# A change to a kernel

A Trainium2 kernel in Tile for eight cores. Each change is traced through the code before it is run; then its result is given, and at the end why.

## The inputs

From the reference program:

~~~python
kernel_name = 'mk_conv_preact_d1_conv_nchw384_9683d1'
_drawn_inputs = setup_float32
def setup_float32(seed: int = 0):
    np.random.seed(seed)
    _w = jnp.asarray
    def _rec_inputs():
        import jax
        import jax.numpy as jnp
        _gk = jax.random.key(0)
        x = -0.0002221 + 1 * jax.random.normal(jax.random.fold_in(_gk, 1), (16, 384, 64, 64), jnp.float32)
        return x
    x = _rec_inputs()
    def _L0_conv_setup():
        import jax, jax.numpy as jnp
        import numpy as np
        DIM = 384
        HEAD_DIM = 32
        NUM_HEADS = DIM // HEAD_DIM
        DOWN = 2
        EPS = 1e-12
        def conv1x1(x, w, b):
            y = jnp.einsum('oc,bchw->bohw', w, x)
            if b is not None:
                y = y + b[None, :, None, None]
            return y
        key = jax.random.key(0)
        ks = jax.random.split(key, 7)
        s = 1.0 / np.sqrt(DIM)
        x = jax.random.normal(ks[0], (16, DIM, 64, 64), dtype=jnp.float32)
        qk_w = jax.random.normal(ks[1], (2 * DIM, DIM), dtype=jnp.float32) * s
        qk_b = jax.random.normal(ks[2], (2 * DIM,), dtype=jnp.float32) * 0.02
        v_w = jax.random.normal(ks[3], (DIM, DIM), dtype=jnp.float32) * s
        v_b = jax.random.normal(ks[4], (DIM,), dtype=jnp.float32) * 0.02
        proj_w = jax.random.normal(ks[5], (DIM, DIM), dtype=jnp.float32) * s
        proj_b = jax.random.normal(ks[6], (DIM,), dtype=jnp.float32) * 0.02
        temperature = jnp.ones((NUM_HEADS, 1, 1), dtype=jnp.float32)
        return {'x': x, 'qk_w': qk_w, 'qk_b': qk_b, 'v_w': v_w, 'v_b': v_b, 'proj_w': proj_w, 'proj_b': proj_b, 'temperature': temperature}
    _L0_conv_all = _L0_conv_setup()
    _L0_conv_in = {k: v for k, v in _L0_conv_all.items() if k in ('qk_w', 'qk_b', 'v_w', 'v_b', 'proj_w', 'proj_b', 'temperature', )}
    del _L0_conv_all
    return {
        "x": x,
        "L0_conv_qk_w": _L0_conv_in["qk_w"],
        "L0_conv_qk_b": _L0_conv_in["qk_b"],
        "L0_conv_v_w": _L0_conv_in["v_w"],
        "L0_conv_v_b": _L0_conv_in["v_b"],
        "L0_conv_proj_w": _L0_conv_in["proj_w"],
        "L0_conv_proj_b": _L0_conv_in["proj_b"],
        "L0_conv_temperature": _L0_conv_in["temperature"],
    }
def setup_float32(seed=0):
    import zlib
    import numpy as np
    out = dict(_drawn_inputs(seed))
    spreads = {'L0_conv_temperature': (1.0, 0.6)}
    factors = {'L0_conv_qk_w': 36.521, 'L0_conv_qk_b': 64.0, 'L0_conv_v_b': 22.959}
    for name, (base, spread) in spreads.items():
        noise = np.random.default_rng([zlib.crc32(name.encode()), seed]).standard_normal(out[name].shape)
        drawn = base * np.exp(spread * noise) if base else spread * noise
        out[name] = jnp.asarray(drawn.astype(out[name].dtype))
    for name, factor in factors.items():
        out[name] = (out[name] * factor).astype(out[name].dtype)
    return out
def setup_inputs():
    return {k: jnp.asarray(v).astype(jnp.bfloat16) for k, v in setup_float32(0).items()}
~~~

## The kernel

This version passes the check below. Parts that the changes do not touch are left out, as marked.

~~~python
from concourse import bass, mybir
from concourse.libnrt import ArmIdentity, PhysicalAddress
from concourse.replica_groups import get_dma_mask_from_physical
BF = mybir.dt.bfloat16
F32 = mybir.dt.float32
ALU = mybir.AluOpType
AF = mybir.ActivationFunctionType
AX = mybir.AxisListType
ET = mybir.EngineType
C = 384
KC = 3
UPX = 1024
NU = 4
NB = 2
NPIX = 4096
NDS = 1024
NS = 8
FLOOR = (1e-12 / 32.0) ** 2
def input_shard_spec():
    return {"x": (("core_a", "core_b", "hbm"), None, None, None)}
def _arm_table():
    table = {}
    for k in range(512):
        arm = ArmIdentity(k, n=512)
        table[(arm.node_id_4, arm.logical)] = arm.pa
    return table
def kernel(tc, ins, outs):
# ... lines 28 to 32 left out
    p_w, p_b = ins["L0_conv_proj_w"], ins["L0_conv_proj_b"]
    temp = ins["L0_conv_temperature"]
    phys = _arm_table()
    xv = x.rearrange("b (k p) h w -> b p k (h w)", p=128)
    ov = out.rearrange("b (k p) h w -> b p k (h w)", p=128)
# ... lines 38 to 43 left out
    ):
        recv = [
            [rp.tile([128, 2, KC, 512], BF, name=f"recv_{s}_{j}") for j in range(2)]
            for s in range(1, 8)
        ]
        def ps(name, tag, shape=(128, 512), dt=F32):
            return psp.tile(list(shape), dt, name=name, tag=tag, bufs=1)
# ... lines 51 to 54 left out
        ) as cc:
# ... lines 56 to 58 left out
            first_tile = pp.tile([128, 2, KC, 256], BF, name="x_first")
            for b in range(NB):
# ... lines 61 to 63 left out
                for j, n in enumerate(cuts):
# ... lines 65 to 67 left out
                    else:
                        t = pp.tile([128, n // h, KC, h], BF, name=f"x_{b}_{j}")[:]
# ... lines 70 to 72 left out
            def halves(b):
                out_ = []
                for t, px, n in pieces[b]:
                    h = min(n, 512)
                    out_ += [(t[:, j], px + j * h, h) for j in range(n // h)]
                return out_
            wqk = pp.tile([128, 6, C], BF, name="wqk")
            wv = pp.tile([128, KC, C], BF, name="wv")
            pw = pp.tile([128, KC, C], BF, name="pw")
            bcol = pp.tile([128, 2 * KC], BF, name="bcol")
            vbc = pp.tile([128, KC], BF, name="vbc")
            pbc = pp.tile([128, KC], BF, name="pbc")
            tcol = pp.tile([128, KC], BF, name="tcol")
            def load_x(b):
                for ap, px, n in sorted(halves(b), key=lambda h: (h[2] == 256, h[1])):
                    nc.sync.dma_start(out=ap, in_=xv[b][:, :, px : px + n])
# ... lines 89 to 97 left out
            nc.sync.dma_start(out=pw[:], in_=p_w.rearrange("(t p) c -> p t c", p=128))
            nc.sync.dma_start(out=wv[:], in_=v_w.rearrange("(t p) c -> p t c", p=128))
            nc.sync.dma_start(out=vbc[:], in_=v_b.rearrange("(k p) -> p k", p=128))
            nc.sync.dma_start(out=pbc[:], in_=p_b.rearrange("(k p) -> p k", p=128))
            load_x(1)
            ident = pp.tile([128, 128], BF, name="ident")
            indt = pp.tile([128, KC, 32], F32, name="indt")
            indTt = pp.tile([128, C], BF, name="indTt")
            gst = [pp.tile([128, 2, 2], BF, name=f"gs{b}") for b in range(NB)]
            first_y = pp.tile([128, 2, KC, 256], BF, name="y_first")
            ones = pp.tile([128, 512], BF, name="ones")
            avg = pp.tile([128, 2, 128], BF, name="avg")
            eights = pp.tile([128, 1], BF, name="eights")
            xT = pp.tile([128, 2 * NU, 400], BF, name="xT")
            adiag = pp.tile([128, KC, 128], BF, name="adiag")
            wqkT = [pp.tile([128, KC, C], BF, name=f"ws{q}") for q in range(2)]
            T01 = [pp.tile([128, KC, NS], F32, name=f"T{b}") for b in range(NB)]
            T2s = [pp.tile([128, KC, 2, 2], F32, name=f"TT{b}") for b in range(NB)]
            tkd = pp.tile([128, KC, 128], BF, name="tkd")
            tqr = pp.tile([128, 128], BF, name="tqr")
            tcm = pp.tile([128, KC + 1, 2 * KC], BF, name="tcm")
            pTs = pp.tile([128, KC, C], BF, name="pTs")
            mask = pp.tile([128, 4, 32], F32, name="mask")
            indb = pp.tile([128, KC, 32], BF, name="indb")
            onesf = pp.tile([128, 1], F32, name="onesf")
# ... lines 123 to 127 left out
            for b in range(NB):
                nc.vector.memset(T01[b][:], 0.0)
                nc.vector.memset(T2s[b][:], 0.0)
                nc.vector.memset(gst[b][:], 0.0)
            nc.vector.memset(xT[:, :, C : C + 1], 1.0)
            nc.vector.memset(mask[:], 0.0)
            for g in range(4):
# ... lines 135 to 143 left out
            tcs = pp.tile([128, KC], F32, name="tcs")
            def make_indicators():
                nc.gpsimd.memset(indt[:], 1.0 / (12 * NPIX))
                nc.gpsimd.affine_select(
                    out=indt[:], in_=indt[:], compare_op=ALU.is_ge, fill=0.0,
                    base=0, pattern=[[128, KC], [-12, 32]], channel_multiplier=1,
                )
                nc.gpsimd.affine_select(
                    out=indt[:], in_=indt[:], compare_op=ALU.is_ge, fill=0.0,
                    base=11, pattern=[[-128, KC], [12, 32]], channel_multiplier=-1,
                )
                nc.gpsimd.tensor_scalar(indb[:], indt[:], 12.0 * NPIX, None, ALU.mult)
            pbf = pp.tile([128, KC], F32, name="pbf")
            def make_indicators_t():
                nc.gpsimd.memset(indTt[:], 1.0)
                nc.gpsimd.affine_select(
                    out=indTt[:], in_=indTt[:], compare_op=ALU.is_ge, fill=0.0,
                    base=0, pattern=[[1, C]], channel_multiplier=-12,
                )
                nc.gpsimd.affine_select(
                    out=indTt[:], in_=indTt[:], compare_op=ALU.is_ge, fill=0.0,
                    base=11, pattern=[[-1, C]], channel_multiplier=12,
                )
            def warm(n, tag, cols=512):
                t = ps("warm", tag)
                for _ in range(n):
                    nc.tensor.matmul(
                        t[:, 0:cols], lhsT=ones[:, 0:128], rhs=ones[:, 0:cols], start=True, stop=True
                    )
            def copy(eng, out_, in_):
                if eng is nc.scalar:
                    nc.scalar.copy(out_, in_)
                else:
                    eng.tensor_copy(out_, in_)
            def batch(b):
                first = b == 0
                sml = nc.gpsimd if first else nc.vector
                V = nc.vector
# ... lines 182 to 186 left out
                G = [ps(f"G{k}", f"A{k}") for k in range(KC)]
                rows = [
                    wp.tile([128, KC, 256], BF, name=f"rows{i}", tag="rows", bufs=3)
# ... lines 190 to 193 left out
                sqp = ps("sqp", "D1")
                proc = [*range(1, 2 * NU), 0] if first else [*range(2 * NU)]
                def square_tt(eng, i, ks, piece=None):
                    tag = "sq" if eng is nc.gpsimd else "sqv"
                    junk = wp.tile([128, len(ks), 512], BF, name=tag, tag=tag, bufs=3 if eng is nc.gpsimd else 2)
                    for j, (ap, off, n) in enumerate(spans[proc[i]]):
                        if piece not in (None, j):
                            continue
                        src, dst = ap[:, ks[0] : ks[-1] + 1, :], junk[:, :, off : off + n]
                        eng.tensor_tensor(dst, src, src, ALU.mult)
                        for d, k in enumerate(ks):
                            sqs.setdefault(i, []).extend(
                                (junk[:, d, off + m : off + m + 128], k) for m in range(0, n, 128)
                            )
                def square_act(i, k, piece=None):
                    junk = wp.tile([128, 512], BF, name="junka", tag="junka", bufs=1)
                    for j, (ap, off, n) in enumerate(spans[proc[i]]):
                        if piece in (None, j):
                            nc.scalar.activation(
                                junk[:, off : off + n], ap[:, k, :], AF.Square,
                                accum_out=T2[:, k, 0, 1:2] if piece == 0 else T[:, k, i + j : i + j + 1],
                            )
                def square_sum(i):
                    n = len(sqs[i])
                    for j, (sq, k) in enumerate(sqs[i]):
                        nc.tensor.matmul(
                            sqp[:, 0:32], lhsT=sq, rhs=indb[:, k, :],
                            start=(i == 0 and j == 0), stop=(i == last and j == n - 1), skip_group_check=True,
                        )
                def row_add(i, piece=None):
                    for j, (ap, off, n) in enumerate(spans[proc[i]]):
                        if piece not in (None, j):
                            continue
                        rv = ap.rearrange("p k (r a w) -> p k r a w", a=2, w=64)
                        dst = rows[i][:, :, off // 2 : (off + n) // 2].rearrange("p k (r w) -> p k r w", w=64)
                        V.tensor_tensor(dst, rv[:, :, :, 0], rv[:, :, :, 1], ALU.add)
                def fold(src, lo, n, dst, at):
                    h = n // 2
                    V.tensor_tensor(
                        dst[:, :, at : at + h], src[:, :, lo : lo + h], src[:, :, lo + h : lo + n], ALU.add
                    )
                def transp_shift(i):
                    tp = tps[i] = ps(f"tp{i}", ("B0", "B1", "D0")[i % 3])
                    nc.tensor.matmul(
                        tp[:, 0:C], lhsT=avg[:, 1], rhs=arow[:], start=True, stop=False, skip_group_check=True
                    )
                def transp(i):
                    if i < last:
                        tps[i] = ps(f"tp{i}", ("B0", "B1", "D0")[i % 3])
                    tp = tps[i]
                    for k in range(KC):
                        v = rows[i][:, k, :].rearrange("p (w e) -> p e w", e=2)
                        for j in range(2):
                            nc.tensor.matmul(
                                tp[:, k * 128 : (k + 1) * 128], lhsT=v[:, j], rhs=ident[:],
                                start=(j == 0 and i < last), stop=(j == 1), skip_group_check=i == last,
                            )
                def gram(i, cols=True, ks=range(KC)):
                    st, sp = i == 0, i >= 2 * NU - 2
                    skip = i == 2 * NU - 1
                    for k in ks:
                        nc.tensor.matmul(
                            G[k][:, k * 128 : C], lhsT=xT[:, i, k * 128 : (k + 1) * 128],
                            rhs=xT[:, i, k * 128 : C], start=st, stop=sp, skip_group_check=skip,
                        )
                        if cols:
                            col_sum(i, k)
                def col_sum(i, k):
                    nc.tensor.matmul(
                        sqp[:, 32 + k : 33 + k], lhsT=xT[:, i, k * 128 : (k + 1) * 128],
                        rhs=xT[:, i, C : C + 1],
                        start=(i == 0 and k == 0 and not first), stop=(i >= last - 1 and k == KC - 1),
                        skip_group_check=True,
                    )
                wT = [None] * KC
                def w_transpose(k, os=range(6)):
                    if wT[k] is None:
                        wT[k] = ps(f"wT{k}", ("B0", "B1", "D0")[k], (128, 2 * C), BF)
                    for o in os:
                        nc.tensor.transpose(
                            wT[k][:, o * 128 : (o + 1) * 128], wqk[:, o, k * 128 : (k + 1) * 128], ident[:]
                        )
                f64 = wp.tile([128, KC, 128], BF, name="f64", tag="f64", bufs=1)
                f32 = wp.tile([128, KC, 64], BF, name="f32", tag="f32", bufs=1)
                arow = wp.tile([128, C], BF, name="arow", tag="arow", bufs=1)
                a8 = wp.tile([128, KC], F32, name="a8", tag="a8", bufs=2)
                a7 = wp.tile([128, KC], F32, name="a7", tag="a7", bufs=2)
                def shifted(i):
                    V.tensor_tensor(xT[:, i, 0:C], tps[i][:, 0:C], arow[:], ALU.subtract)
                for i in range(last):
# ... lines 284 to 302 left out
                    elif i > 1:
# ... lines 304 to 317 left out
                        if i == 4:
                            V.tensor_copy(a8[:], ac[:, 0:KC])
                            sml.tensor_scalar(a7[:], a8[:], 0.875, None, ALU.mult)
                i, r7 = last, rows[last]
                if first:
                    row_add(i, 0)
# ... lines 324 to 331 left out
                    gram(i - 1, ks=(1, 2))
                    square_sum(i - 1)
                    square_tt(nc.gpsimd, i, [2], 1)
                    square_tt(V, i, [0], 1)
                    fold(r7, 0, 256, f64, 0)
# ... lines 337 to 354 left out
                if first:
                    make_indicators_t()
                    nc.gpsimd.tensor_scalar(tcs[:], tcol[:], float(2**30), None, ALU.mult)
                    nc.gpsimd.tensor_copy(pbf[:], pbc[:])
                    sqc = wp.tile([128, 32], F32, name="sqc", tag="sqc", bufs=1)
                    V.tensor_copy(sqc[:], sqp[:, 0:32])
                copy(nc.scalar if first else V, xT[:, last, 0:C], tps[last][:, 0:C])
                w_transpose(0, range(KC, 2 * KC))
                gram(last, False)
                wraw = wp.tile([128, C], BF, name="wraw", tag="wraw", bufs=1)
                nc.scalar.copy(wraw[:], wT[0][:, C : 2 * C])
                sc = wp.tile([128, KC], F32, name="sc", tag="sc", bufs=2)
                ssh = wp.tile([128, KC], F32, name="ssh", tag="ssh", bufs=2)
                sml.tensor_tensor(sc[:], T2[:, :, 0, 0], T2[:, :, 1, 0], ALU.add)
                sml.tensor_tensor(ssh[:], sc[:], a8[:], ALU.subtract)
                gp = ps("gp", "D0")
                for k in range(KC):
                    nc.tensor.matmul(
                        gp[0:32, 0:4], lhsT=indt[:, k, :], rhs=T2[:, k].rearrange("p j t -> p (j t)"),
                        start=(k == 0), stop=(k == KC - 1),
                    )
                if first:
                    nc.tensor.matmul(
                        gp[0:32, 1:2], lhsT=sqc[:], rhs=onesf[:], start=False, stop=True,
                        skip_group_check=True,
                    )
                Gc = wp.tile([128, KC, C], BF, name="Gc", tag="Gc", bufs=1)
                def g_evac(k, eng):
                    copy(eng, Gc[:, k, k * 128 : C], G[k][:, k * 128 : C])
                g_evac(0, nc.scalar)
                g_evac(1, nc.scalar)
                gs = wp.tile([32, 4], F32, name="gs", tag="gs", bufs=2)
                V.tensor_reduce(gs[:, 0:2], gp[0:32, 0:4].rearrange("p (j t) -> p t j", t=2), AX.X, ALU.add)
# ... lines 388 to 391 left out
                gh = gst[b][0:32]
                V.tensor_scalar(gs[:, 2:3], gs[:, 2:3], 0.0, 1e-5, ALU.min, ALU.subtract)
                V.tensor_copy(gh[:, 0, 0:1], gs[:, 0:1])
                nc.scalar.activation(gs[:, 3:4], gs[:, 2:3], AF.Ln, scale=-1.0)
                V.tensor_tensor(gh[:, 1, 0:1], gs[:, 0:1], gh[:, 0, 0:1], ALU.subtract)
                nc.scalar.activation(gh[:, 0, 1:2], gs[:, 3:4], AF.Exp, scale=-0.5)
                low = ps("low", "C0", (128, 2 * C), BF)
# ... lines 399 to 406 left out
                bp = ps("bp", "D1")
                for k in range(KC):
                    for j in range(2):
                        nc.tensor.matmul(
                            bp[:, 2 * k : 2 * k + 2], lhsT=indTt[:, k * 128 : (k + 1) * 128],
                            rhs=gst[b][:, j, :], start=(j == 0), stop=(j == 1),
                        )
                mr = wp.tile([128, KC, 2], F32, name="mr", tag="mr", bufs=2)
                V.tensor_copy(mr[:].rearrange("p k t -> p (k t)"), bp[:, 0:6])
                w_transpose(2, range(KC))
                nc.scalar.copy(Gc[:, 1, 0:128], low[:, 0:128])
                nc.scalar.copy(Gc[:, 2, 0:256], low[:, 128:384])
                ws = wqkT
                def w_scale(eng, part, k):
                    src = wraw[:] if (part, k) == (1, 0) else wT[k][:, part * C : (part + 1) * C]
                    if eng is nc.scalar:
                        nc.scalar.activation(ws[part][:, k, :], src, AF.Copy, scale=mr[:, k, 1:2])
                    else:
                        V.tensor_scalar(ws[part][:, k, :], src, mr[:, k, 1:2], None, ALU.mult)
                uf = wp.tile([128, KC], F32, name="uf", tag="uf", bufs=2)
                ub = wp.tile([128, KC, 2], BF, name="ub", tag="ub", bufs=2)
                sml.tensor_scalar(ub[:, :, 1], ssh[:], 1.0 / NPIX, None, ALU.mult)
                sml.tensor_scalar(uf[:], sc[:], 1.0 / NPIX, None, ALU.mult)
                nm = wp.tile([128, KC, 2], BF, name="nm", tag="nm", bufs=2)
                nf = wp.tile([128, KC], F32, name="nf", tag="nf", bufs=2)
                sml.tensor_scalar(nf[:], mr[:, :, 0], -1.0, None, ALU.mult)
                sml.tensor_copy(nm[:, :, 0], nf[:])
                sml.tensor_tensor(nm[:, :, 1], nf[:], nm[:, :, 0], ALU.subtract)
                H = [wp.tile([128, KC, C], BF, name=f"H{p}", tag=f"H{p}", bufs=1) for p in range(2)]
                E = [wp.tile([128, KC, C], BF, name=f"E{p}", tag=f"E{p}", bufs=1) for p in range(2)]
                hp = [None, None]
                def h_one(part, k, c):
                    nc.tensor.matmul(
                        hp[part][c][:, 0:C], lhsT=Gc[:, k, c * 128 : (c + 1) * 128],
                        rhs=ws[part][:, k, :], start=(k == 0), stop=(k == KC - 1),
                    )
                def h0_col(c):
                    for k in range(c + 1):
                        nc.tensor.matmul(
                            hp[0][c][:, 0:C], lhsT=Gh[:, c, :] if k == c else Gc[:, k, c * 128 : (c + 1) * 128],
                            rhs=ws[0][:, k, :], start=(k == 0), stop=(k == c),
                        )
                def h_evac(part, c, eng):
                    if eng is nc.scalar:
                        nc.scalar.activation(H[part][:, c, :], hp[part][c][:, 0:C], AF.Copy, scale=(2 - part) / 16384)
                    else:
                        V.tensor_scalar(H[part][:, c, :], hp[part][c][:, 0:C], 1.0 / 16384, None, ALU.mult)
                def e_mul(part, c):
                    V.tensor_tensor(E[part][:, c, :], H[part][:, c, :], ws[part][:, c, :], ALU.mult)
                w_scale(V, 1, 0)
                w_scale(nc.scalar, 1, 1)
                w_scale(nc.scalar, 1, 2)
                hp[1] = [ps(f"H1{c}", ("A0", "D1", "A1")[c]) for c in range(KC)]
                def h_row(part, k, cs=range(KC)):
                    for c in cs:
                        h_one(part, k, c)
                h_row(1, 0)
                Gh = wp.tile([128, KC, 128], BF, name="Gh", tag="Gh", bufs=1)
                for k in range(KC):
                    sml.tensor_scalar(Gh[:, k, :], Gc[:, k, k * 128 : (k + 1) * 128], 0.5, None, ALU.mult)
                V.tensor_tensor(ub[:, :, 0], uf[:], mr[:, :, 0], ALU.subtract)
                w_scale(V, 0, 0)
                w_scale(V, 0, 1)
                if first:
                    wvs = wp.tile([128, KC, C], BF, name="wvs", tag="wvs", bufs=1)
                    def v_scale(eng, c, src):
                        if eng is nc.scalar:
                            nc.scalar.activation(wvs[:, c, :], src, AF.Copy, scale=mr[:, c, 1:2])
                        else:
                            V.tensor_scalar(wvs[:, c, :], src, mr[:, c, 1:2], None, ALU.mult)
                h_row(1, 1)
                h_row(1, 2)
                if first:
                    for e in range(KC):
                        nc.tensor.transpose(
                            low[:, C + e * 128 : C + (e + 1) * 128], wv[:, e, 256:384], ident[:]
                        )
                w_scale(V, 0, 2)
                if first:
                    v_scale(nc.scalar, 2, low[:, C : 2 * C])
# ... lines 487 to 500 left out
                tsq = wp.tile([128, KC, 2], F32, name="tsq", tag="tsq", bufs=2)
                tk2 = wp.tile([128, KC], F32, name="tk2", tag="tk2", bufs=1)
                tqs = wp.tile([128, 2, KC], F32, name="tqs", tag="tqs", bufs=2)
                tq2 = wp.tile([128, KC], BF, name="tq2", tag="tq2", bufs=1)
# ... lines 505 to 507 left out
                tkdg = wp.tile([128, KC, 128], BF, name="tkdg", tag="tkdg", bufs=1)
# ... lines 509 to 527 left out
                if first:
                    wvp = [ps(f"wvT{c}", ("A1", "A2")[c], (128, C), BF) for c in range(2)]
                    def wv_transpose(c):
                        for e in range(KC):
                            nc.tensor.transpose(
                                wvp[c][:, e * 128 : (e + 1) * 128], wv[:, e, c * 128 : (c + 1) * 128], ident[:]
                            )
# ... lines 535 to 544 left out
                if first:
                    vfirst = wp.tile([128, KC, 2, 256], BF, name="vfirst", tag="vfirst", bufs=1)
                    vp = [[None] * KC, [None] * KC]
                    def v_mm(q, e):
                        vp[q][e] = ps(f"v{q}{e}", (("A0", "A1", "A2"), ("B0", "B1", "D0"))[q][e])
                        for c in (2, 1, 0):
                            nc.tensor.matmul(
                                vp[q][e][:, 0:256], lhsT=wvs[:, c, e * 128 : (e + 1) * 128],
                                rhs=first_tile[:, q, c, :], start=(c == 2), stop=(c == 0),
                            )
# ... lines 555 to 562 left out
                S = ps("S", "D1")
                def s_main(gs):
                    for g in gs:
                        gsl = slice(32 * g, 32 * g + 32)
                        for d in range(KC):
                            hs = slice(d * 128 + 32 * g, d * 128 + 32 * g + 32)
                            for k in range(KC):
                                nc.tensor.matmul(
                                    S[gsl, 32 * d : 32 * d + 32], lhsT=ws[0][:, k, hs], rhs=H[1][:, k, hs],
                                    start=(k == 0 and d == 0), stop=False, skip_group_check=True,
                                )
# ... lines 574 to 613 left out
                nrm = wp.tile([128, 99], F32, name="nrm", tag="nrm", bufs=1)
                if first:
                    bv = wp.tile([128, KC], F32, name="bv", tag="bv", bufs=1)
                    def v_bias(j):
                        V.tensor_tensor(
                            bv[:], vbc[:] if j == 0 else bv[:],
                            bvp[:, 0:6].rearrange("p (e j) -> p e j", j=2)[:, :, j], ALU.add,
                        )
                    def v_evac(q, e):
                        nc.scalar.activation(
                            vfirst[:, e, q, :], vp[q][e][:, 0:256], AF.Identity, bias=bv[:, e : e + 1]
                        )
                def bc(t):
                    return t[:].unsqueeze(2).broadcast_to([128, KC, 32])
                L = wp.tile([128, KC, 32], F32, name="L", tag="L", bufs=1)
                def norm_ln(part, lo, hi):
                    V.tensor_scalar(nrm[:, lo:hi], part[:, 0 : hi - lo], FLOOR, None, ALU.max)
                    nc.scalar.activation(nrm[:, lo:hi], nrm[:, lo:hi], AF.Ln, scale=float(2**30))
                def norm_exp(lo, hi):
                    nc.scalar.activation(nrm[:, lo:hi], nrm[:, lo:hi], AF.Exp, scale=-0.5)
                norm_ln(nn, 0, 96)
# ... lines 635 to 643 left out
                mx = wp.tile([128, KC], F32, name="mx", tag="mx", bufs=1)
                V.tensor_reduce(mx[:], L[:], AX.X, ALU.max)
                if first:
                    bvp = ps("bvp", "C0")
                    for e in range(KC):
                        for c in range(KC):
                            nc.tensor.matmul(
                                bvp[:, 2 * e : 2 * e + 2], lhsT=wvs[:, c, e * 128 : (e + 1) * 128],
                                rhs=nm[:, c, :], start=(c == 0), stop=(c == KC - 1),
# ... lines 653 to 668 left out
                sm = wp.tile([128, KC], F32, name="sm", tag="sm", bufs=1)
# ... lines 670 to 677 left out
                PA = wp.tile([128, KC, C], BF, name="PA", tag="PA", bufs=1)
                pap = [ps(f"PA{e}", ("C0", "D1", "A0")[e]) for e in range(KC)]
# ... lines 680 to 689 left out
                        def y_mm(o, e):
                            nc.tensor.matmul(
                                pt[o][:, 0:256], lhsT=PA[:, e, o * 128 : (o + 1) * 128],
                                rhs=vfirst[:, e, q, :], start=(e == 0 and o != 1), stop=(e == KC - 1),
                            )
# ... lines 695 to 715 left out
                weff = wp.tile([128, KC, C], BF, name="weff", tag="weff", bufs=1)
                wep = [ps(f"We{c}", ("A1", "A2", "C0")[c]) for c in range(KC)]
                for c in range(KC):
                    for e in range(KC):
                        nc.tensor.matmul(
                            wep[c][:, 0:C], lhsT=wv[:, e, c * 128 : (c + 1) * 128], rhs=PA[:, e, :],
                            start=(e == 0), stop=(e == KC - 1),
                        )
                def w_evac(eng, c, lo, hi):
                    if eng is nc.scalar:
                        nc.scalar.activation(weff[:, c, lo:hi], wep[c][:, lo:hi], AF.Copy, scale=mr[:, c, 1:2])
                    else:
                        V.tensor_scalar(weff[:, c, lo:hi], wep[c][:, lo:hi], mr[:, c, 1:2], None, ALU.mult)
# ... lines 729 to 739 left out
                for o in range(KC):
                    for c in range(KC):
                        nc.tensor.matmul(
                            bps[:, 4 + 2 * o : 6 + 2 * o], lhsT=weff[:, c, o * 128 : (o + 1) * 128],
                            rhs=nm[:, c, :], start=(c == 0), stop=(c == KC - 1),
                        )
                bo = wp.tile([128, KC], F32, name="bo", tag="bo", bufs=2)
# ... lines 747 to 777 left out
            def parts(k, r):
                return KC if rounds[k][3] == 256 and r in (1, 2) else 1
            with tc.manual_schedule(engines={ET.SP, ET.Pool}):
                for arm in tc.SwitchCoreId([ET.Pool, ET.SP]):
                    r = arm.logical % 8
                    base = arm.logical - r
                    if r == 0:
                        cc.wait_entry_barrier(synchronizes=[t[:] for q in recv for t in q])
                        def store(i, px, n, src, o=slice(0, KC)):
                            h = min(n, 512)
                            for j in range(n // h):
                                lo = px + j * h
                                nc.sync.dma_start(out=ov[i][:, o, lo : lo + h], in_=src[:, j, o])
                        def own(k, o=slice(0, KC)):
                            b, t, px, n = rounds[k]
                            store(b, px, n, t, o)
                        def landing(s, k):
                            n = rounds[k][3]
                            h = min(n, 512)
                            flat = recv[s - 1][k % 2][:].rearrange("p h k w -> p (h k w)")
                            return flat[:, 0 : KC * n].rearrange("p (h k w) -> p h k w", k=KC, w=h)
                        own(0)
                        pending = []
                        def give_credit():
                            k, s = pending.pop(0)
                            peer = phys[(arm.node_id_4, base + s)]
                            mask = get_dma_mask_from_physical(arm.pa.phys, peer.phys)
                            cc.remote_sem_update(
                                credit[k % 2], pid=peer.pnc, routing_id=peer.rid,
                                dma_engine_mask=mask & -mask, release=[recv[s - 1][k % 2][:]],
                            )
# ... lines 809 to 825 left out
                    else:
                        root = phys[(arm.node_id_4, base)]
                        mask = get_dma_mask_from_physical(arm.pa.phys, root.phys)
                        for k, (b, t, px, n) in enumerate(rounds):
                            if k >= 2:
                                cc.wait_inc(credit[k % 2], 1, acquire=[], block_collective=True)
                            dst = recv[r - 1][k % 2][:].rearrange("p h k w -> p (h k w)")
                            src = t.rearrange("p h k w -> p (h k w)")
# ... lines 834 to 841 left out
~~~

## The check

Each version is built for the chip and then run in the instruction-level simulator with its race detector on. The run must end, and the outputs must be finite and agree with the reference within bounds. A version can fail by a data race, a semaphore race, a deadlock, NaN or inf, wrong values, a read of memory that it has not written, or a refusal by the build. The simulator fills memory that was never written with NaN and refuses most reads of bytes that still belong to an earlier tile. Tile gives a tile its slot at its first write; tiles of one tag take their slots in the order in which the code first writes them, while other ready work may be reordered; a deadlock over slots is found when the kernel is built.

## Change 1, to the kernel above

~~~diff
--- before.py
+++ after.py
@@ -33,8 +33,8 @@
     p_w, p_b = ins["L0_conv_proj_w"], ins["L0_conv_proj_b"]
     temp = ins["L0_conv_temperature"]
     phys = _arm_table()
-    xv = x.rearrange("b (k p) h w -> b p k (h w)", p=128)
-    ov = out.rearrange("b (k p) h w -> b p k (h w)", p=128)
+    xv = x.rearrange("b (p k) h w -> b p k (h w)", p=128)
+    ov = out.rearrange("b (p k) h w -> b p k (h w)", p=128)
     with (
         tc.sbuf_pool(name="persist", bufs=1) as pp,
         tc.sbuf_pool(name="work", bufs=1) as wp,
@@ -95,15 +95,13 @@
                     out=tcol[32 * g : 32 * g + 32, :],
                     in_=tv[g : g + 1, :].broadcast_to([32, KC]),
                 )
-            nc.sync.dma_start(out=pw[:], in_=p_w.rearrange("(t p) c -> p t c", p=128))
+            nc.sync.dma_start(out=pw[:], in_=p_w.rearrange("(p t) c -> p t c", p=128))
             nc.sync.dma_start(out=wv[:], in_=v_w.rearrange("(t p) c -> p t c", p=128))
             nc.sync.dma_start(out=vbc[:], in_=v_b.rearrange("(k p) -> p k", p=128))
-            nc.sync.dma_start(out=pbc[:], in_=p_b.rearrange("(k p) -> p k", p=128))
+            nc.sync.dma_start(out=pbc[:], in_=p_b.rearrange("(p k) -> p k", p=128))
             load_x(1)
             ident = pp.tile([128, 128], BF, name="ident")
-            indt = pp.tile([128, KC, 32], F32, name="indt")
-            indTt = pp.tile([128, C], BF, name="indTt")
-            gst = [pp.tile([128, 2, 2], BF, name=f"gs{b}") for b in range(NB)]
+            indt = pp.tile([128, 32, 4], F32, name="indt")
             first_y = pp.tile([128, 2, KC, 256], BF, name="y_first")
             ones = pp.tile([128, 512], BF, name="ones")
             avg = pp.tile([128, 2, 128], BF, name="avg")
@@ -112,13 +110,13 @@
             adiag = pp.tile([128, KC, 128], BF, name="adiag")
             wqkT = [pp.tile([128, KC, C], BF, name=f"ws{q}") for q in range(2)]
             T01 = [pp.tile([128, KC, NS], F32, name=f"T{b}") for b in range(NB)]
-            T2s = [pp.tile([128, KC, 2, 2], F32, name=f"TT{b}") for b in range(NB)]
+            T2s = [pp.tile([128, KC, 3, 2], F32, name=f"TT{b}") for b in range(NB)]
             tkd = pp.tile([128, KC, 128], BF, name="tkd")
             tqr = pp.tile([128, 128], BF, name="tqr")
             tcm = pp.tile([128, KC + 1, 2 * KC], BF, name="tcm")
             pTs = pp.tile([128, KC, C], BF, name="pTs")
             mask = pp.tile([128, 4, 32], F32, name="mask")
-            indb = pp.tile([128, KC, 32], BF, name="indb")
+            indb = pp.tile([128, 32], BF, name="indb")
             onesf = pp.tile([128, 1], F32, name="onesf")
             nc.scalar.preload_act_table_set("natural_log_exp_and_others")
             nc.vector.memset(ones[:], 1.0)
@@ -128,7 +126,6 @@
             for b in range(NB):
                 nc.vector.memset(T01[b][:], 0.0)
                 nc.vector.memset(T2s[b][:], 0.0)
-                nc.vector.memset(gst[b][:], 0.0)
             nc.vector.memset(xT[:, :, C : C + 1], 1.0)
             nc.vector.memset(mask[:], 0.0)
             for g in range(4):
@@ -146,24 +143,14 @@
                 nc.gpsimd.memset(indt[:], 1.0 / (12 * NPIX))
                 nc.gpsimd.affine_select(
                     out=indt[:], in_=indt[:], compare_op=ALU.is_ge, fill=0.0,
-                    base=0, pattern=[[128, KC], [-12, 32]], channel_multiplier=1,
+                    base=0, pattern=[[-4, 32], [0, 4]], channel_multiplier=1,
                 )
                 nc.gpsimd.affine_select(
                     out=indt[:], in_=indt[:], compare_op=ALU.is_ge, fill=0.0,
-                    base=11, pattern=[[-128, KC], [12, 32]], channel_multiplier=-1,
+                    base=3, pattern=[[4, 32], [0, 4]], channel_multiplier=-1,
                 )
-                nc.gpsimd.tensor_scalar(indb[:], indt[:], 12.0 * NPIX, None, ALU.mult)
+                nc.gpsimd.tensor_scalar(indb[:], indt[:, :, 0], 12.0 * NPIX, None, ALU.mult)
             pbf = pp.tile([128, KC], F32, name="pbf")
-            def make_indicators_t():
-                nc.gpsimd.memset(indTt[:], 1.0)
-                nc.gpsimd.affine_select(
-                    out=indTt[:], in_=indTt[:], compare_op=ALU.is_ge, fill=0.0,
-                    base=0, pattern=[[1, C]], channel_multiplier=-12,
-                )
-                nc.gpsimd.affine_select(
-                    out=indTt[:], in_=indTt[:], compare_op=ALU.is_ge, fill=0.0,
-                    base=11, pattern=[[-1, C]], channel_multiplier=12,
-                )
             def warm(n, tag, cols=512):
                 t = ps("warm", tag)
                 for _ in range(n):
@@ -211,13 +198,13 @@
                         if piece in (None, j):
                             nc.scalar.activation(
                                 junk[:, off : off + n], ap[:, k, :], AF.Square,
-                                accum_out=T2[:, k, 0, 1:2] if piece == 0 else T[:, k, i + j : i + j + 1],
+                                accum_out=T[:, k, i : i + 1] if piece is None else T2[:, k, 2 * piece, 1:2],
                             )
                 def square_sum(i):
                     n = len(sqs[i])
                     for j, (sq, k) in enumerate(sqs[i]):
                         nc.tensor.matmul(
-                            sqp[:, 0:32], lhsT=sq, rhs=indb[:, k, :],
+                            sqp[:, 0:32], lhsT=sq, rhs=indb[:],
                             start=(i == 0 and j == 0), stop=(i == last and j == n - 1), skip_group_check=True,
                         )
                 def row_add(i, piece=None):
@@ -271,7 +258,7 @@
                         wT[k] = ps(f"wT{k}", ("B0", "B1", "D0")[k], (128, 2 * C), BF)
                     for o in os:
                         nc.tensor.transpose(
-                            wT[k][:, o * 128 : (o + 1) * 128], wqk[:, o, k * 128 : (k + 1) * 128], ident[:]
+                            wT[k][:, o * 128 : (o + 1) * 128], wqk[:, o, k:C:KC], ident[:]
                         )
                 f64 = wp.tile([128, KC, 128], BF, name="f64", tag="f64", bufs=1)
                 f32 = wp.tile([128, KC, 64], BF, name="f32", tag="f32", bufs=1)
@@ -317,7 +304,7 @@
                                 )
                         if i == 4:
                             V.tensor_copy(a8[:], ac[:, 0:KC])
-                            sml.tensor_scalar(a7[:], a8[:], 0.875, None, ALU.mult)
+                            V.tensor_scalar(a7[:], a8[:], 0.875, None, ALU.mult)
                 i, r7 = last, rows[last]
                 if first:
                     row_add(i, 0)
@@ -329,10 +316,10 @@
                     transp_shift(i)
                     gram(i - 1, ks=(0,))
                     transp(i)
+                    square_sum(i - 1)
                     gram(i - 1, ks=(1, 2))
-                    square_sum(i - 1)
                     square_tt(nc.gpsimd, i, [2], 1)
-                    square_tt(V, i, [0], 1)
+                    square_act(i, 0, 1)
                     fold(r7, 0, 256, f64, 0)
                     square_tt(V, i, [1], 1)
                     fold(f64, 0, 128, f32, 0)
@@ -353,14 +340,12 @@
                 V.tensor_reduce(T2[:, :, 1, 0], f32[:], AX.X, ALU.add)
                 V.tensor_tensor(T2[:, :, 0, 0], sqp[:, 32:35], a7[:], ALU.add)
                 if first:
-                    make_indicators_t()
                     nc.gpsimd.tensor_scalar(tcs[:], tcol[:], float(2**30), None, ALU.mult)
                     nc.gpsimd.tensor_copy(pbf[:], pbc[:])
-                    sqc = wp.tile([128, 32], F32, name="sqc", tag="sqc", bufs=1)
-                    V.tensor_copy(sqc[:], sqp[:, 0:32])
+                    sqc = wp.tile([128, 32, 4], F32, name="sqc", tag="sqc", bufs=1)
+                    V.tensor_copy(sqc[:], sqp[:, 0:32].unsqueeze(2).broadcast_to([128, 32, 4]))
                 copy(nc.scalar if first else V, xT[:, last, 0:C], tps[last][:, 0:C])
                 w_transpose(0, range(KC, 2 * KC))
-                gram(last, False)
                 wraw = wp.tile([128, C], BF, name="wraw", tag="wraw", bufs=1)
                 nc.scalar.copy(wraw[:], wT[0][:, C : 2 * C])
                 sc = wp.tile([128, KC], F32, name="sc", tag="sc", bufs=2)
@@ -368,34 +353,34 @@
                 sml.tensor_tensor(sc[:], T2[:, :, 0, 0], T2[:, :, 1, 0], ALU.add)
                 sml.tensor_tensor(ssh[:], sc[:], a8[:], ALU.subtract)
                 gp = ps("gp", "D0")
-                for k in range(KC):
+                nc.tensor.matmul(
+                    gp[:, 0 : 6 * KC], lhsT=indt[:].rearrange("p g r -> p (g r)"),
+                    rhs=T2[:].rearrange("p k j t -> p (k j t)"), start=True, stop=True,
+                )
+                if first:
                     nc.tensor.matmul(
-                        gp[0:32, 0:4], lhsT=indt[:, k, :], rhs=T2[:, k].rearrange("p j t -> p (j t)"),
-                        start=(k == 0), stop=(k == KC - 1),
-                    )
-                if first:
-                    nc.tensor.matmul(
-                        gp[0:32, 1:2], lhsT=sqc[:], rhs=onesf[:], start=False, stop=True,
+                        gp[:, 1:2], lhsT=sqc[:].rearrange("p g r -> p (g r)"), rhs=onesf[:], start=False, stop=True,
                         skip_group_check=True,
                     )
+                gram(last, False)
                 Gc = wp.tile([128, KC, C], BF, name="Gc", tag="Gc", bufs=1)
                 def g_evac(k, eng):
                     copy(eng, Gc[:, k, k * 128 : C], G[k][:, k * 128 : C])
                 g_evac(0, nc.scalar)
                 g_evac(1, nc.scalar)
-                gs = wp.tile([32, 4], F32, name="gs", tag="gs", bufs=2)
-                V.tensor_reduce(gs[:, 0:2], gp[0:32, 0:4].rearrange("p (j t) -> p t j", t=2), AX.X, ALU.add)
+                gs = wp.tile([128, 4], F32, name="gs", tag="gs", bufs=2)
+                V.tensor_reduce(
+                    gs[:, 0:2], gp[:, 0 : 6 * KC].rearrange("p (m t) -> p t m", t=2), AX.X, ALU.add
+                )
                 V.scalar_tensor_tensor(
                     out=gs[:, 2:3], in0=gs[:, 0:1], scalar=gs[:, 0:1], in1=gs[:, 1:2],
                     op0=ALU.mult, op1=ALU.subtract,
                 )
-                gh = gst[b][0:32]
                 V.tensor_scalar(gs[:, 2:3], gs[:, 2:3], 0.0, 1e-5, ALU.min, ALU.subtract)
-                V.tensor_copy(gh[:, 0, 0:1], gs[:, 0:1])
                 nc.scalar.activation(gs[:, 3:4], gs[:, 2:3], AF.Ln, scale=-1.0)
-                V.tensor_tensor(gh[:, 1, 0:1], gs[:, 0:1], gh[:, 0, 0:1], ALU.subtract)
-                nc.scalar.activation(gh[:, 0, 1:2], gs[:, 3:4], AF.Exp, scale=-0.5)
-                low = ps("low", "C0", (128, 2 * C), BF)
+                nc.scalar.activation(gs[:, 3:4], gs[:, 3:4], AF.Exp, scale=-0.5)
+                mean, rstd = gs[:, 0:1], gs[:, 3:4]
+                low = ps("low", "C0", (128, C), BF)
                 w_transpose(1, range(KC, 2 * KC))
                 w_transpose(2, range(KC, 2 * KC))
                 g_evac(2, V)
@@ -404,34 +389,28 @@
                 nc.tensor.transpose(low[:, 256:384], Gc[:, 1, 256:384], ident[:])
                 w_transpose(0, range(KC))
                 w_transpose(1, range(KC))
-                bp = ps("bp", "D1")
-                for k in range(KC):
-                    for j in range(2):
-                        nc.tensor.matmul(
-                            bp[:, 2 * k : 2 * k + 2], lhsT=indTt[:, k * 128 : (k + 1) * 128],
-                            rhs=gst[b][:, j, :], start=(j == 0), stop=(j == 1),
-                        )
-                mr = wp.tile([128, KC, 2], F32, name="mr", tag="mr", bufs=2)
-                V.tensor_copy(mr[:].rearrange("p k t -> p (k t)"), bp[:, 0:6])
                 w_transpose(2, range(KC))
+                if first:
+                    wvp2 = ps("wvT2", "A2", (128, C), BF)
+                    for e in range(KC):
+                        nc.tensor.transpose(wvp2[:, e * 128 : (e + 1) * 128], wv[:, e, 2:C:KC], ident[:])
                 nc.scalar.copy(Gc[:, 1, 0:128], low[:, 0:128])
                 nc.scalar.copy(Gc[:, 2, 0:256], low[:, 128:384])
                 ws = wqkT
                 def w_scale(eng, part, k):
                     src = wraw[:] if (part, k) == (1, 0) else wT[k][:, part * C : (part + 1) * C]
                     if eng is nc.scalar:
-                        nc.scalar.activation(ws[part][:, k, :], src, AF.Copy, scale=mr[:, k, 1:2])
+                        nc.scalar.activation(ws[part][:, k, :], src, AF.Copy, scale=rstd)
                     else:
-                        V.tensor_scalar(ws[part][:, k, :], src, mr[:, k, 1:2], None, ALU.mult)
-                uf = wp.tile([128, KC], F32, name="uf", tag="uf", bufs=2)
+                        V.tensor_scalar(ws[part][:, k, :], src, rstd, None, ALU.mult)
                 ub = wp.tile([128, KC, 2], BF, name="ub", tag="ub", bufs=2)
                 sml.tensor_scalar(ub[:, :, 1], ssh[:], 1.0 / NPIX, None, ALU.mult)
-                sml.tensor_scalar(uf[:], sc[:], 1.0 / NPIX, None, ALU.mult)
-                nm = wp.tile([128, KC, 2], BF, name="nm", tag="nm", bufs=2)
-                nf = wp.tile([128, KC], F32, name="nf", tag="nf", bufs=2)
-                sml.tensor_scalar(nf[:], mr[:, :, 0], -1.0, None, ALU.mult)
-                sml.tensor_copy(nm[:, :, 0], nf[:])
-                sml.tensor_tensor(nm[:, :, 1], nf[:], nm[:, :, 0], ALU.subtract)
+                V.tensor_scalar(ub[:, :, 0], sc[:], 1.0 / NPIX, mean, ALU.mult, ALU.subtract)
+                nm = wp.tile([128, 2], BF, name="nm", tag="nm", bufs=2)
+                nf = wp.tile([128, 1], F32, name="nf", tag="nf", bufs=2)
+                sml.tensor_scalar(nf[:], mean, -1.0, None, ALU.mult)
+                sml.tensor_copy(nm[:, 0:1], nf[:])
+                sml.tensor_tensor(nm[:, 1:2], nf[:], nm[:, 0:1], ALU.subtract)
                 H = [wp.tile([128, KC, C], BF, name=f"H{p}", tag=f"H{p}", bufs=1) for p in range(2)]
                 E = [wp.tile([128, KC, C], BF, name=f"E{p}", tag=f"E{p}", bufs=1) for p in range(2)]
                 hp = [None, None]
@@ -464,26 +443,20 @@
                 Gh = wp.tile([128, KC, 128], BF, name="Gh", tag="Gh", bufs=1)
                 for k in range(KC):
                     sml.tensor_scalar(Gh[:, k, :], Gc[:, k, k * 128 : (k + 1) * 128], 0.5, None, ALU.mult)
-                V.tensor_tensor(ub[:, :, 0], uf[:], mr[:, :, 0], ALU.subtract)
                 w_scale(V, 0, 0)
                 w_scale(V, 0, 1)
                 if first:
                     wvs = wp.tile([128, KC, C], BF, name="wvs", tag="wvs", bufs=1)
                     def v_scale(eng, c, src):
                         if eng is nc.scalar:
-                            nc.scalar.activation(wvs[:, c, :], src, AF.Copy, scale=mr[:, c, 1:2])
+                            nc.scalar.activation(wvs[:, c, :], src, AF.Copy, scale=rstd)
                         else:
-                            V.tensor_scalar(wvs[:, c, :], src, mr[:, c, 1:2], None, ALU.mult)
+                            V.tensor_scalar(wvs[:, c, :], src, rstd, None, ALU.mult)
+                if first:
+                    v_scale(nc.scalar, 2, wvp2[:])
                 h_row(1, 1)
                 h_row(1, 2)
-                if first:
-                    for e in range(KC):
-                        nc.tensor.transpose(
-                            low[:, C + e * 128 : C + (e + 1) * 128], wv[:, e, 256:384], ident[:]
-                        )
                 w_scale(V, 0, 2)
-                if first:
-                    v_scale(nc.scalar, 2, low[:, C : 2 * C])
                 tp = ps("tcol", "C0")
                 for j in (3, 4, 5, 0, 1, 2):
                     part, d = divmod(j, KC)
@@ -530,7 +503,7 @@
                     def wv_transpose(c):
                         for e in range(KC):
                             nc.tensor.transpose(
-                                wvp[c][:, e * 128 : (e + 1) * 128], wv[:, e, c * 128 : (c + 1) * 128], ident[:]
+                                wvp[c][:, e * 128 : (e + 1) * 128], wv[:, e, c:C:KC], ident[:]
                             )
                 h_evac(0, 0, nc.scalar)
                 e_mul(0, 0)
@@ -649,7 +622,7 @@
                         for c in range(KC):
                             nc.tensor.matmul(
                                 bvp[:, 2 * e : 2 * e + 2], lhsT=wvs[:, c, e * 128 : (e + 1) * 128],
-                                rhs=nm[:, c, :], start=(c == 0), stop=(c == KC - 1),
+                                rhs=nm[:], start=(c == 0), stop=(c == KC - 1),
                             )
                     for q, e in ((0, 0), (0, 1), (0, 2), (1, 0)):
                         v_mm(q, e)
@@ -718,14 +691,14 @@
                 for c in range(KC):
                     for e in range(KC):
                         nc.tensor.matmul(
-                            wep[c][:, 0:C], lhsT=wv[:, e, c * 128 : (c + 1) * 128], rhs=PA[:, e, :],
+                            wep[c][:, 0:C], lhsT=wv[:, e, c:C:KC], rhs=PA[:, e, :],
                             start=(e == 0), stop=(e == KC - 1),
                         )
                 def w_evac(eng, c, lo, hi):
                     if eng is nc.scalar:
-                        nc.scalar.activation(weff[:, c, lo:hi], wep[c][:, lo:hi], AF.Copy, scale=mr[:, c, 1:2])
+                        nc.scalar.activation(weff[:, c, lo:hi], wep[c][:, lo:hi], AF.Copy, scale=rstd)
                     else:
-                        V.tensor_scalar(weff[:, c, lo:hi], wep[c][:, lo:hi], mr[:, c, 1:2], None, ALU.mult)
+                        V.tensor_scalar(weff[:, c, lo:hi], wep[c][:, lo:hi], rstd, None, ALU.mult)
                 w_evac(V, 0, 0, C)
                 w_evac(nc.scalar, 1, 0, C)
                 w_evac(V, 2, 0, C)
@@ -741,7 +714,7 @@
                     for c in range(KC):
                         nc.tensor.matmul(
                             bps[:, 4 + 2 * o : 6 + 2 * o], lhsT=weff[:, c, o * 128 : (o + 1) * 128],
-                            rhs=nm[:, c, :], start=(c == 0), stop=(c == KC - 1),
+                            rhs=nm[:], start=(c == 0), stop=(c == KC - 1),
                         )
                 bo = wp.tile([128, KC], F32, name="bo", tag="bo", bufs=2)
                 V.tensor_tensor(bo[:], bps[:, 0:KC], pbc[:], ALU.add)
~~~

### Trace

1. The hunks in diff order.
 - `xv`, `ov`: channel becomes 3p+k instead of 128k+p.
 - `pw`, `pbc` loads take `(p t)` and `(p k)`; `wv`, `vbc` loads stay.
 - `indt` becomes [128,32,4] F32; `indTt`, `gst`, `make_indicators_t` go; `T2s` becomes [128,3,3,2]; `indb` becomes [128,32].
 - `square_act` gets new accumulator columns; `square_sum` uses `indb[:]`.
 - `w_transpose`, `wv_transpose` and `wep` read columns `k:C:KC` or `c:C:KC`.
 - `a7` moves to VectorE; `square_sum(i - 1)` moves before part of `gram`; `square_act(i, 0, 1)` replaces a VectorE square.
 - `sqc` becomes [128,32,4]; `gp` becomes one [128,18] product plus one column; `gram(last, False)` moves after it.
 - `gs` is [128,4] and gives `mean`, `rstd`; `bp` (tag D1), `mr` and `uf` go; `low` shrinks to C columns; `wvp2` is new on tag A2; `nm` is [128,2].

2. Are channels consistent on the input side? `wqk[:, o, k:C:KC]` for k=0 names columns 0,3,...,381; k=1 gives 1,...,382; k=2 gives 2,...,383. Each has 128 columns, and the transpose puts channel 3p+k on partition p. `x` block k holds the same channel there. `xT`, `G`, `Gc`, `H` and `E` all use position 128k+p, on both sides of each product, so the order cancels. The query and key rows (`o` blocks) and `bcol` are untouched. Consistent.

3. Value path. `wv` rows keep (t p), so blocks `e` match `vbc`. Its columns `c:C:KC` land on partitions as channel 3p+c, in `wvp`, `wvp2` and `wep`. These meet `first_tile[:, q, c, :]` or x block c. The last block, c=2, ends at column 383, inside 384. No mismatch.

4. Output side. `pw[p,t,:]` is row 3p+t. The code that builds `pTs` is left out; with block t transposed to columns 128t+p, output block o carries channel 3p+o. `pbc[p,o]` is bias 3p+o and `ov` stores block o at 3p+o. Remote cores' slabs go through the same `ov` on the root via `store`. Printed ends agree.

5. Does `indt` name the groups? Group of channel 3p+k is (3p+k)//12 = p//4 for k<3. The selects keep p-4g>=0 and 3+4g-p>=0. For g=0 that is p 0..3; g=15, p 60..63; g=31, p 124..127. The pattern [32],[4] matches the tile shape, and the zero step copies each column four times. Flattened column m=4g+r therefore gives partition m its own group's sum. `indb` reads `indt[:, :, 0]` and becomes 1.0.

6. Is every square counted once? `T2` flattens to 3·3·2=18 columns, and `"p (m t) -> p t m"` sums nine per t. t=0 holds [k,0,0], [k,1,0] and the zeroed [k,2,0]. t=1 holds [k,0,1] (piece 0), [k,2,1] (piece 1) and slot 1. The reduction of `T` into `T2` is left out. All slots have the memset of `T2s[b][:]`, so none is unwritten.

7. Could `square_act` with `piece is None` lose a span by writing `T[:, k, i : i + 1]` twice? It would if a unit had two spans. In the old code two spans at i=7 would name column 8 of `NS = 8`, out of range, and at i<7 span 1 would share the column of unit i+1. The printed split tile is `x_first`, two pieces of 256 for unit 0, which `proc` puts last in batch 0, where pieces 0 and 1 are named. `cuts` is left out. Nothing printed shows a double write.

8. The replaced square: `square_tt(V, i, [0], 1)` vanishes, so `sqs[7]` loses its four k=0 slices of piece 1, and ScalarE adds the same 256 pixels into T2[:,0,2,1]. `square_sum` takes n from the list, so the stop still falls on the real last matmul. Counted once.

9. `sqc`: `sqp[:, 0:32]` is [pixel, group], copied four times; 32·4=128 columns match `gp` partitions. The product with `onesf` lands in column 1, a t=1 slot of the sum. The first `gp` matmul with start covers all 128 partitions and 18 columns; the PSUM page of the Trainium skill says a later matmul without the first flag adds where the bits are set. The second therefore adds. `gram` writes A0..A2, different banks, so moving it does not disturb `gp`.

10. `gp` on D0: the prior tile is tp5, read by `shifted(5)`; the next is wT2, first written after the `tensor_reduce` in code order. No cycle: that reduce waits only on matmuls already issued before wT2's transposes.

11. Moved `square_sum(i - 1)`: unit 6, i>0, so no start flag; it touches `sqp[:, 0:32]` while column sums use 32:35. Neither clears the other.

12. Does `wvp2` on A2 trap anything? Its predecessor `G[2]` is last read by `g_evac(2, V)`, issued before. `wvp2` is written after `w_transpose(2, range(KC))`, and read by `v_scale(nc.scalar, 2, wvp2[:])` before `h_row(1, 1)`. Between them `hp[1]` takes A0, D1, A1 only. ScalarE reaches that read after `w_scale(...,1,1)` and `(1,2)`, whose inputs are wT1, wT2 and `rstd`, all from earlier PE work. The next A2 tile comes later in the code. D1 without `bp` passes from `sqp` to H11; `sqp` is read by `sqc` and the T2 sum earlier. `low` now has 384 bf16 columns and its transposes end at 384. Closed.

13. Statistics: gs[:,2] = mean² - E2, min 0, minus 1e-5, then Ln with scale -1 has a positive argument; Exp(-0.5·) gives 1/sqrt. `rstd` and `mean` stay in `gs`, bufs=2 for two batches, so the late read in `w_evac` sees a live slot. `ub[:, :, 0]` = sc/4096 - mean, as `uf - mr` gave. `sc` and `ssh` are written before it.

14. Operand legality: `rstd` is a [128,1] F32 SBUF scalar; GpSimd reads only `mean`, `nf`, `nm`, `ssh`, all SBUF. Transposes of bf16 write contiguous even runs of 128 elements. `nm[:]` hi and lo columns serve every c, because the mean depends on p alone. Semaphores and credits are untouched.

15. Weighing: no certain fault appears. The riskiest new access is `wvp2` in A2, closed by `g_evac(2, V)` ahead and the `v_scale` ahead of later A2 users. Residual doubt lies in left-out uses of `mr`, in `cuts`, and in the `pTs` build. The forecast is a pass.

Verdict before the run: it passes the check (chance of passing: 86 in 100).

### Result

The version passed the check.

## Why change 1 passed

A near version read memory that it had not written, or went out of bounds:

~~~text
concourse.bass_interp.WorkerFailure: Worker process crashed during simulation: 1 (exit code 1), 2 (exit code 1), 3 (exit code 1), 4 (exit code 1), 5 (exit code 1), 6 (exit code 1), 7 (exit code 1), 8 (exit code 1)
Worker 1 raised RuntimeError: Attempt to read data for sbuf tensor ws0_174 (id: 44) accessed memory that's uninitialized
(The other workers' errors are in this exception's `raised`, and on stderr.)
~~~

From that version to this one:

~~~diff
--- before.py
+++ after.py
@@ -457,4 +457,5 @@
                 h_row(1, 1)
                 h_row(1, 2)
+                w_scale(V, 0, 2)
                 tp = ps("tcol", "C0")
                 for j in (3, 4, 5, 0, 1, 2):
~~~

The change takes out the `low` transposes above `w_scale(V, 0, 2)` and the `v_scale` call below it, and puts a `v_scale` that reads `wvp2[:]` ahead of `h_row(1, 1)`. Between the two removed blocks the `w_scale` line has to stay. It is the printed writer of `ws[0][:, 2, :]`: `w_scale(V, 0, 0)` and `w_scale(V, 0, 1)` fill only blocks 0 and 1, and the earlier calls fill part 1. Later code reads block 2: `h0_col` takes `rhs=ws[0][:, k, :]` up to k=c, and `s_main` loads `ws[0][:, k, hs]` for every k.

The near version differs by that line alone, and its message names `ws0_174`, the tile named `ws0`, as uninitialized. Which of the reads came first is not named; it is likely one in batch 0, because `wqkT` is persistent and no earlier batch had filled the block. All eight workers failed, which fits code that every core runs before `SwitchCoreId`.

The source is still live where the call stands: wT2 holds part 0 from `w_transpose(2, range(KC))`, and `rstd` stays in `gs`. The deciding rule, that a read of never-written bytes is refused for reads like these of `ws[0]` (matmul operands and VectorE inputs), comes from the check's text and the message.

On a chip. No chip run of this version is shown, and a pass in the simulator leaves that open.

The trace in hindsight. The forecast was right. Its reasons cover the channel order (steps 2 to 5), the statistics (6, 9, 13) and the new A2 tile (12), and these hold. The kept write of `ws[0]` block 2, between two removed blocks, was never examined; step 12 follows only `wvp2` through that place.

Step 8 is false: "`sqs[7]` loses its four k=0 slices of piece 1". Piece 1 has n=256 and `range(0, n, 128)` gives two slices. Its conclusion, counted once, still stands.

Step 14 is false where it says that "GpSimd reads only `mean`, `nf`, `nm`, `ssh`". In batch 0 `sml` is GpSimd, so it also reads `T2`, `a8`, `sc` and `Gc`, and `make_indicators` reads `indt`. These too are SBUF tiles, so its conclusion on legality stands.

Steps 4, 6 and 7 rest on left-out lines: the `pTs` build, the reduction of `T`, and `cuts`. The pass settles for this input that these yield right values, and that no executed line still needs `mr`.

To carry over. When a change removes or moves blocks on both sides of a write that fills one block of a persistent tile, list every block that later loops read and find the call that writes each before the first read.
